# A change to a kernel

A Trainium2 kernel in raw Bass. Each change is traced through the code before it is run; then its result is given, and at the end why.

## The inputs

From the reference program:

~~~python
kernel_name = 'mk_adj_resnorm_d2_adj_r2_2bbd15'
~~~

The reference program's inputs, by name, type and shape:

~~~text
x: float32 [16, 512, 256]
adj: int32 [16, 512, 512]
L0_gnn_attn_w: float32 [3, 512]
L0_gnn_attn_b: float32 [3]
L0_gnn_W1: float32 [3, 256, 1024]
L0_gnn_b1: float32 [3, 1024]
L0_gnn_W2: float32 [3, 1024, 256]
L0_gnn_b2: float32 [3, 256]
L0_gnn_g1: float32 [3, 256]
L0_gnn_beta1: float32 [3, 256]
L0_gnn_g2: float32 [3, 256]
L0_gnn_beta2: float32 [3, 256]
L1_gnn_W_proj: float32 [256, 256]
L1_gnn_W_att: float32 [8, 64]
L1_gnn_b_att: float32 [8]
~~~

## The kernel

This version passes the check below. Parts that the changes do not touch are left out, as marked.

~~~python
from collections import defaultdict
from contextlib import ExitStack
import concourse.bass as bass
from concourse import mybir
F32 = mybir.dt.float32
BF16 = mybir.dt.bfloat16
I32 = mybir.dt.int32
ALU = mybir.AluOpType
ACT = mybir.ActivationFunctionType
AX = mybir.AxisListType
P = 128
GRAPHS, N, D = 16, 512, 256
LAYERS, FF, HEADS, HD = 3, 1024, 8, 32
T = N // P
DT = D // P
FT = FF // P
PAIRS = GRAPHS // 2
SLOTS = 2 * LAYERS
EPS = 1e-5
SLOPE = 0.2
BIG = float(2 ** 100)
LEAST = -3.0e38
BANKS = 2
PARTS = 2
# ... lines 25 to 34 stand in the diff
CONSTS = 13
class Counts:
    def __init__(self):
        self.n = defaultdict(int)
    def skip(self, name, k=1):
        self.n[name] += k
# ... lines 41 to 43 left out
    def due(self, name, k=1):
        self.n[name] += k
        return self.n[name] > 0
    def now(self, name):
        return self.n[name]
def unit_of(u):
    return u // SLOTS, u % SLOTS % 2, u % SLOTS // 2
def made(g):
    p, k = g // SLOTS - 1, g % SLOTS
    table = MADE_AT_LAST if p == PAIRS - 2 else MADE_IN_SLOT
    first = 2 * HEADS * p + sum(table[:k])
    return list(range(first, first + table[k])) if p >= 0 else []
def turned(g):
    return made(g - 1) if g else []
# ... lines 58 to 63 stand in the diff
def first_ends(g):
    p, k = g // SLOTS, g % SLOTS
    return 2 * p if k == SLOTS - 1 else 2 * p - 1 if k == 0 and p else None
def build(nc, x, adj, attn_w, attn_b, w1, b1, w2, b2, g1, beta1, g2, beta2, w_proj, w_att, b_att, out,
          scr_n, scr_t):
    ctx = ExitStack()
    with ctx:
        def sb(name, shape, dt=F32):
            return ctx.enter_context(nc.sbuf_tensor(name, shape, dt))
        def pb(name, shape, dt=F32):
            return ctx.enter_context(nc.psum_tensor(name, shape, dt))
# ... lines 75 to 81 left out
        g1_row = sb("g1_row", [P, LAYERS, D])
        g2_row = sb("g2_row", [P, LAYERS, D])
        be2_row = sb("be2_row", [P, LAYERS, D])
# ... lines 85 to 92 stand in the diff
        xs = [sb(f"xs{s}", [P, T, D + 1]) for s in range(2)]
        mask0 = [sb(f"mask0_{s}", [P, T, N], BF16) for s in range(2)]
        mask1 = [sb(f"mask1_{s}", [P, T, N], BF16) for s in range(2)]
# ... lines 96 to 99 left out
        y_att = sb("y_att", [P, T, D])
# ... lines 101 to 104 left out
        prob0 = sb("prob0", [P, T, N])
        prob1 = [sb(f"prob1_{i}", [P, T, N]) for i in range(RING)]
        junk = prob0[:].rearrange("p t (a d) -> p t a d", a=2)
        raw0 = sb("raw0", [P, 2, T])
        col0 = sb("col0", [P, T])
# ... lines 110 to 115 stand in the diff
        up0, low0 = sb("up0", [P, T]), sb("low0", [P, T])
        up1, low1 = sb("up1", [P, RING, T]), sb("low1", [P, RING, T])
# ... lines 118 to 124 left out
        b2_in = prob1[1][:].rearrange("p t n -> p (t n)")[:, 0:LAYERS * D]
        watt_in = prob1[2][:].rearrange("p t n -> p (t n)")[:, 0:2 * D]
        prod = prob1[2][:, 2, 0:D]
# ... lines 128 to 136 stand in the diff
        av1_h = av1[:].rearrange("p (t i k) -> p t i k", t=T, i=SIDE)
        ff1 = [ffn[0], av0[0], av0[1], ffn[1]]
        def xT(graph):
# ... lines 140 to 147 stand in the diff
        s_colT, s_cols = sem("colT"), sem("cols")
        s_xin = [sem("xin0"), sem("xin1")]
# ... lines 150 to 155 stand in the diff
        s_ve, s_rstd, s_shift = sem("ve"), sem("rstd"), [sem("shift0"), sem("shift1")]
        s_hn, s_hT, s_hTe, s_ff1, s_gelu = sem("hn"), sem("hT"), sem("hTe"), sem("ff1"), sem("gelu")
        s_ff2, s_ff2e, s_hmul, s_x = sem("ff2"), sem("ff2e"), sem("hmul"), sem("x")
        s_x1T, s_x1Te, s_proj, s_xpe = sem("x1T"), sem("x1Te"), sem("proj"), sem("xpe")
        s_x1, s_ends, s_out = sem("x1"), sem("ends"), sem("out")
# ... lines 161 to 166 stand in the diff
            return xin[s] if l == 0 else xs[s]
        def rows(table, l):
            return table[:, l, :].unsqueeze(1).broadcast_to([P, T, D])
        def ring(q):
            return prob1[q % RING]
# ... lines 172 to 174 left out
        def _(sp):
            def load_x(graph):
                sp.dma_start(xin[graph % 2][:, :, 0:D], nodes(x, graph)).then_inc(s_xin[graph % 2], 16)
            def load_adj(graph):
                sp.dma_start(adj_sb[:], nodes(adj, graph)).then_inc(s_adj, 16)
            def load_x0(graph):
                sp.dma_start(x0r[:], nodes(x, graph)).then_inc(s_x0, 16)
            def bcast(dst, src):
                sp.dma_start(dst, src.partition_broadcast(P)).then_inc(s_const, 16)
            def column(dst, src):
                sp.dma_start(dst, src).then_inc(s_const, 16)
            def rows_in(src, at, n):
                column(col_rows[at:at + n, :], src.rearrange("l (t p) -> (l t) p", p=P))
            def store_out(graph):
                sp.wait_ge(s_out, graph + 1)
                sp.dma_start(nodes(out, graph), o1[:]).then_inc(s_outst, 16)
# ... lines 191 to 205 left out
            for l in range(LAYERS):
                sp.dma_start(w1_sb[:, l], w1[l].rearrange("(t p) f -> p t f", p=P)).then_inc(s_wts, 16)
                sp.dma_start(w2_sb[:, l], w2[l].rearrange("(t p) f -> p t f", p=P)).then_inc(s_wts, 16)
            load_x(1)
# ... lines 210 to 245 stand in the diff
                pool.wait_ge(s_ve, c("ve"))
                nc.gpsimd.tensor_tensor(rstd[which][:], veps[which][:], mhalf[:], ALU.pow).then_inc(s_rstd, 1)
                if which not in (ATTENDED, RESIDUAL):
                    c.skip("rstd")
                else:
                    pool.wait_ge(s_rstd, c("rstd"))
                    nc.gpsimd.tensor_tensor(shift[which][:], nmean[which][:], rstd[which][:], ALU.mult).then_inc(s_shift[which], 1)
            inverse_deviation(ATTENDED)
# ... lines 254 to 269 stand in the diff
            c = Counts()
            act.wait_ge(s_colT, 1)
            nc.scalar.copy(cols[:], ffn[0][:, 0:COLS]).then_inc(s_cols, 1)
            act.wait_ge(s_cols, 1)
            c.skip("arg", -LINES)
            def straight(q, t):
                if t == 0:
                    act.wait_ge(s_nm, c("nm"))
# ... lines 278 to 284 stand in the diff
                nc.scalar.activation(dst[:, t, :], pT[t % BANKS][:], ACT.Exp).then_inc(s_prob, 1)
            def transposed(dt, l):
                act.wait_ge(s_hT, c("hT"))
                nc.scalar.activation(hT[:, dt, :], av0[dt][:], ACT.Identity, bias=be1_col[:, l, dt:dt + 1],
                                     scale=g1_col[:, l, dt:dt + 1]).then_inc(s_hTe, 1)
            def gelu(l, f):
                act.wait_ge(s_ff1, c("ff1"))
                nc.scalar.activation(G[:, f, :], ff1[f % len(ff1)][:], ACT.Gelu,
                                     bias=b1_col[:, l, f:f + 1]).then_inc(s_gelu, 1)
            def head_rows(q):
                act.wait_ge(s_av1, c("av1"))
                nc.scalar.copy(rows_of(q), av1[0:AT + HD + 1, :]).then_inc(s_oT, 1)
            def normalise(which, src, dst, done):
                act.wait_ge(s_shift[which], c(f"shift{which}"))
                for t in range(T):
                    last = nc.scalar.activation(dst[:, t, 0:D], src[:, t, :], ACT.Identity, bias=shift[which][:, t:t + 1],
                                                scale=rstd[which][:, t:t + 1])
                last.then_inc(done, 1)
            def first_network_out(graph):
                if graph > 1:
                    act.wait_ge(s_ends, graph - 1)
                normalise(RESIDUAL, x0r, l1x[graph % 2], s_x1)
            def state_out(graph, dt):
                act.wait_ge(s_x1T, c("x1T"))
                nc.scalar.copy(xT(graph)[:, dt, :], av1[:]).then_inc(s_x1Te, 1)
            def values_out(graph, t):
                s = graph % 2
# ... lines 312 to 317 stand in the diff
                probabilities(None, t)
            normalise(ATTENDED, y_att, xs[0], s_hn)
            for dt in range(DT):
                transposed(dt, 0)
            for g in range(UNITS):
                p, s, l = unit_of(g)
                _, s2, l2 = unit_of(g + 1)
                new, heads = made(g), turned(g)
                one, two, end = sides(heads)
                att = g + 1 < UNITS
                begin, ends = begun(g), first_ends(g)
                for f in range(FT):
                    if begin is not None:
                        if f < DT:
# ... lines 332 to 337 stand in the diff
                    straight(None, 1)
                if heads:
                    probabilities(heads[0], 0)
                    probabilities(heads[0], 1)
# ... lines 342 to 352 left out
                if ends is not None and ends % 2 == 0:
                    first_network_out(ends)
                if not att:
                    for dt in range(DT):
# ... lines 357 to 362 stand in the diff
                if one is not None and not att:
                    head_rows(one)
                for q in heads[1:2]:
                    for t in range(T):
# ... lines 367 to 375 left out
                for q in heads[2:3]:
                    probabilities(q, 1)
                if att:
                    for dt in range(DT):
                        transposed(dt, l2)
                for q in new[1:2]:
                    for t in range(T):
                        straight(q, t)
                for q in heads[2:3]:
                    probabilities(q, 2)
                    probabilities(q, 3)
# ... lines 387 to 421 stand in the diff
                for t in range(T):
                    last = v.bn_aggr(mv[:, t, :], stats[:, t, :])
                last.then_inc(s_dch, 1)
                dve.wait_ge(s_dch, c("dch"))
# ... lines 426 to 433 left out
            def make_masks(s):
# ... lines 435 to 437 left out
                v.tensor_scalar(mask0[s][:], adj_sb[:], 0.0, -BIG, ALU.is_le, ALU.mult).then_inc(s_dch, 1)
                dve.wait_ge(s_dch, c("dch"))
# ... lines 440 to 442 left out
                dve.wait_ge(s_dch, c("dch"))
# ... lines 444 to 447 left out
                last.then_inc(s_masks, 1)
                dve.wait_ge(s_masks, c("masks"))
                v.tensor_scalar(own[s][:], own[s][:], 0.0, -BIG, ALU.is_le, ALU.mult).then_inc(s_dch, 1)
                dve.wait_ge(s_dch, c("dch"))
            def keep_masks(s):
                v.tensor_copy(mask1[s][:], mask0[s][:]).then_inc(s_dch, 1)
                dve.wait_ge(s_dch, c("dch"))
# ... lines 455 to 458 left out
                dve.wait_ge(s_dch, c("dch"))
            def scores(s, l):
                if l == 0:
                    dve.wait_ge(s_xin[s], c(f"xin{s}", 16))
                for a in range(2):
                    for t in range(T):
                        last = v.tensor_tensor_reduce(out=junk[:, t, a, :], in0=state(s, l)[:, t, 0:D], in1=aw_row[:, l, a, :],
                                                      scale=1.0, scalar=0.0, op0=ALU.mult, op1=ALU.add,
                                                      accum_out=raw0[:, a, t:t + 1])
                last.then_inc(s_st, 1)
# ... lines 469 to 479 stand in the diff
                dve.wait_ge(s_dch, c("dch"))
                v.tensor_tensor(up, s, nm[:], ALU.add)
                v.scalar_tensor_tensor(low, s, SLOPE, nm[:], ALU.mult, ALU.add).then_inc(s_nm, 1)
                dve.wait_ge(s_nm, c("nm"))
            def first_targets(s):
# ... lines 485 to 504 stand in the diff
                    head_targets(q, t)
                head_maxima(q)
# ... lines 507 to 513 stand in the diff
                v.reciprocal(rec0[:, t:t + 1], bank[:, D:D + 1]).then_inc(s_dch, 1)
                dve.wait_ge(s_dch, c("dch"))
                v.scalar_tensor_tensor(y_att[:, t, :], bank[:, 0:D], rec0[:, t:t + 1], state(s, l)[:, t, 0:D], ALU.mult,
                                       ALU.add).then_inc(s_av0e, 1)
# ... lines 518 to 543 left out
            def fed_forward(s, part):
# ... lines 545 to 549 left out
                v.tensor_tensor(y, ffn[part][:].rearrange("p (t d) -> p t d", d=D), y, ALU.add).then_inc(s_ff2e, 1)
            def layer_ends(s, l):
                dve.wait_ge(s_ff2e, c("ff2e", PARTS))
                statistics(FED, xs[s])
                for t in range(T):
                    last = v.scalar_tensor_tensor(xs[s][:, t, 0:D], xs[s][:, t, 0:D], mv[:, t, 0:1], g2_row[:, l, :],
                                                  ALU.subtract, ALU.mult)
                last.then_inc(s_dch, 1)
                dve.wait_ge(s_dch, c("dch"))
                dve.wait_ge(s_rstd, c("rstd"))
                for t in range(T):
                    last = v.scalar_tensor_tensor(xs[s][:, t, 0:D], xs[s][:, t, 0:D], rstd[FED][:, t:t + 1],
                                                  be2_row[:, l, :], ALU.mult, ALU.add)
                last.then_inc(s_x, 1)
                dve.wait_ge(s_x, c("x"))
            def first_network_ends(graph):
                dve.wait_ge(s_x0, 16 * (graph + 1))
                v.tensor_tensor(x0r[:], xs[graph % 2][:, :, 0:D], x0r[:], ALU.add).then_inc(s_dch, 1)
                dve.wait_ge(s_dch, c("dch"))
                statistics(RESIDUAL, x0r)
                c.skip("rstd")
# ... lines 571 to 576 stand in the diff
            def heads_out(q):
                h, graph = q % HEADS, q // HEADS
                dve.wait_ge(s_back, c("back"))
                v.reciprocal(rec[:], av1_h[:, :, :, HD]).then_inc(s_dch, 1)
                dve.wait_ge(s_dch, c("dch"))
                if h == 0 and graph:
                    dve.wait_ge(s_outst, 16 * graph)
                v.tensor_tensor(o1[:, :, h * HD:(h + SIDE) * HD].rearrange("p t (i k) -> p t i k", i=SIDE),
                                av1_h[:, :, :, 0:HD], rec[:].unsqueeze(3).broadcast_to([P, T, SIDE, HD]),
                                ALU.mult).then_inc(s_av1e, 1)
            def ends_with(q):
                return (q + SIDE) % HEADS == 0
            def graph_sum(graph):
                dve.wait_ge(s_av1e, (graph + 1) * HEADS // SIDE)
                v.scalar_tensor_tensor(o1[:], o1[:], 0.0, l1x[graph % 2][:], ALU.max, ALU.add).then_inc(s_ends, 1)
                dve.wait_ge(s_ends, graph + 1)
                statistics(LAST, o1)
            def graph_out():
                dve.wait_ge(s_rstd, c("rstd"))
                for t in range(T):
                    last = v.tensor_scalar(o1[:, t, :], o1[:, t, :], mv[:, t, 0:1], rstd[LAST][:, t:t + 1],
                                           ALU.subtract, ALU.mult)
                last.then_inc(s_out, 1)
            for b in xin + xs:
                v.memset(b[:, :, D:D + 1], 1.0)
# ... lines 602 to 608 stand in the diff
            products = prod.rearrange("p (h k) -> p h k", h=HEADS)
            for dt in range(DT):
                for a in range(2):
                    v.tensor_tensor(products, wp_sb[:, dt, 0:D].rearrange("p (h k) -> p h k", h=HEADS),
                                    watt[:, :, a, :], ALU.mult).then_inc(s_dch, 1)
                    dve.wait_ge(s_dch, c("dch"))
                    v.tensor_reduce(wp_sb[:, dt, D + a * HEADS:D + (a + 1) * HEADS], products, AX.X, ALU.add).then_inc(s_dch, 1)
                    dve.wait_ge(s_dch, c("dch"))
# ... lines 617 to 628 stand in the diff
            for t in range(T):
# ... lines 630 to 632 left out
            held = []
            for g in range(UNITS):
                (p, s, l), (_, s2, l2) = unit_of(g), unit_of(g + 1)
                k = g % SLOTS
                att = g + 1 < UNITS
                new = made(g)
                one, two, end = sides(turned(g))
                begin, ends = begun(g), first_ends(g)
# ... lines 641 to 645 left out
                if att:
# ... lines 647 to 665 stand in the diff
                    attention(s2, l2, *new[1:2])
                for i, q in enumerate(new[:-1]):
# ... lines 668 to 681 left out
                if k >= SLOTS - 2:
                    keep_masks(k - SLOTS + 2)
                    if p < PAIRS - 1:
# ... lines 685 to 722 stand in the diff
        @block.tensor
        def _(pe):
# ... lines 725 to 728 left out
            te = nc.tensor
            c.skip("prob", -BANKS)
            prob_at, arg_at = {}, {}
            at = T
            for g in range(UNITS):
# ... lines 734 to 740 stand in the diff
            spent, opened, turning = [0], [0], [0]
            def spread(row, col):
                for t in range(T):
                    last = te.transpose(row[:, t * P:(t + 1) * P], col[:, t:t + 1].broadcast_to([P, P]), ident[:])
                return last
            def first_target_row():
# ... lines 747 to 758 stand in the diff
                    pe.wait_ge(s_prob, c.now("prob"))
# ... lines 760 to 763 left out
            def attend(s, l, u, t):
# ... lines 765 to 767 left out
                if c.due("av0e"):
                    pe.wait_ge(s_av0e, c.now("av0e"))
# ... lines 770 to 772 left out
                last.then_inc(s_av0, 1)
# ... lines 774 to 780 stand in the diff
                    for i in range(SIDE):
                        last = te.matmul(av1[i * AT:i * AT + HD + 1, :], xp[q // HEADS % 2][:, j, q % HEADS + i, :],
# ... lines 783 to 797 left out
            def first_product(l, f):
                if f == 0:
                    pe.wait_ge(s_hTe, c("hTe", DT))
                if f in (0, len(ff1) - 1):
                    if c.due("ff2e"):
                        pe.wait_ge(s_ff2e, c.now("ff2e"))
# ... lines 804 to 809 left out
            def second_product(l, n):
                t, quarter = n // 4, n % 4
                if n in (0, 3):
# ... lines 813 to 819 stand in the diff
                if at + D == T // PARTS * D and quarter == 3:
                    last.then_inc(s_ff2, 1)
            def state_in(graph, dt):
                if dt == 0:
                    pe.wait_ge(s_x1, graph + 1)
                    if spent[0]:
                        pe.wait_ge(s_av1e, spent[0])
                else:
                    pe.wait_ge(s_x1Te, DT * graph + dt)
                turning[0] += 1
                for t in range(T):
                    last = te.transpose(av1[:, t * P:(t + 1) * P], l1x[graph % 2][:, t, dt * P:(dt + 1) * P], ident[:])
                last.then_inc(s_x1T, 1)
            def project(graph, t):
                if t == 0:
                    pe.wait_ge(s_x1Te, DT * graph + DT)
                    if spent[0]:
                        pe.wait_ge(s_av1e, spent[0])
                    opened[0] += 1
                else:
                    pe.wait_ge(s_xpe, T * graph + t)
                for dt in range(DT):
# ... lines 842 to 847 stand in the diff
                between(0)
                turn(unit, 1, prob0)
# ... lines 850 to 861 stand in the diff
            attention(0, 0, 0, lambda i: None)
            for dt in range(DT):
# ... lines 864 to 866 left out
            pe.wait_ge(s_wts, 16 * 2 * LAYERS)
            for g in range(UNITS):
                (_, s, l), (_, s2, l2) = unit_of(g), unit_of(g + 1)
                new, heads = made(g), turned(g)
                one, two, end = sides(heads)
# ... lines 872 to 881 stand in the diff
                        second_product(l, 4 + dt)
                    for t in range(T):
# ... lines 884 to 895 stand in the diff
                for t in range(T):
                    for q in heads[:1]:
                        if t == 2:
                            second_product(l, t)
# ... lines 900 to 907 stand in the diff
                    last_graph_begins()
                if one is not None:
                    attend_heads(one)
                for t in range(T):
                    for q in heads[1:2]:
                        turn(q, t, ring(q))
                    if att or t >= DT:
# ... lines 915 to 924 stand in the diff
                    second_product(l, 10 + t)
                    if t == 0 and two is not None:
                        attend_heads(two)
                    if t == 1 and att:
                        for dt in range(DT):
# ... lines 930 to 961 stand in the diff
_INS = ["x", "adj", "L0_gnn_attn_w", "L0_gnn_attn_b", "L0_gnn_W1", "L0_gnn_b1", "L0_gnn_W2", "L0_gnn_b2",
# ... lines 963 to 979 left out
~~~

## The check

Each version is built for the chip and then run in the instruction-level simulator with its race detector on. The run must end, and the outputs must be finite and agree with the reference within bounds. A version can fail by a data race, a semaphore race, a deadlock, NaN or inf, wrong values, a read of memory that it has not written, or a refusal by the build. The simulator fills memory that was never written with NaN and refuses most reads of bytes that still belong to an earlier tile.

## Change 1, to the kernel above

~~~diff
--- before.py
+++ after.py
@@ -25,10 +25,11 @@
 SIDE = 2
 AT = P // SIDE
 RING = 6
-LINES = 4
+LINES = 3
+ROWS = 2
 UNITS = PAIRS * SLOTS
 MADE_IN_SLOT = [3, 3, 3, 3, 2, 2]
-MADE_AT_LAST = [3, 3, 3, 4, 3, 0]
+MADE_AT_LAST = [3, 3, 3, 3, 3, 1]
 LAST_HEADS = (PAIRS - 1) * 2 * HEADS
 ATTENDED, RESIDUAL, FED, LAST = range(4)
 COLS = LAYERS * (2 * DT + FT)
@@ -58,6 +59,9 @@
 def sides(heads):
     ends = [h - 1 if h % SIDE else None for h in heads] + 4 * [None]
     return ends[0], ends[1], ends[2] if ends[2] is not None else ends[3]
+def ended(g):
+    spent = [two for two in sides(turned(g - 1)) if two is not None and (two + SIDE) % HEADS == 0] if g else []
+    return spent[0] // HEADS if spent else None
 def begun(g):
     p, k = g // SLOTS - 1, g % SLOTS
     return None if p < 0 else {0: 2 * p, 2: 2 * p + 1}.get(k)
@@ -85,8 +89,8 @@
         aw_row = sb("aw_row", [P, LAYERS, 2, D])
         ab_row = sb("ab_row", [P, LAYERS])
         ba_row = sb("ba_row", [P, HEADS])
-        bias = sb("bias", [P, LAYERS, D], BF16)
-        ones_b = sb("ones_b", [P, P], BF16)
+        bias = sb("bias", [P, D], BF16)
+        select = sb("select", [P, LAYERS], BF16)
         ident = sb("ident", [P, P])
         mhalf = sb("mhalf", [P, T])
         xin = [sb(f"xin{s}", [P, T, D + 1]) for s in range(2)]
@@ -110,6 +114,7 @@
         raw1 = [sb(f"raw1_{s}", [P, T, 2 * HEADS]) for s in range(2)]
         s1 = [sb(f"s1_{s}", [P, T, HEADS]) for s in range(2)]
         line = sb("line", [P, LINES, N])
+        trow1 = sb("trow1", [P, ROWS, N])
         mx = sb("mx", [P, T])
         zneg = sb("zneg", [P, T])
         nm = sb("nm", [P, T])
@@ -128,9 +133,8 @@
         col_rows = prob1[3][0:COLS, 0, 0:P]
         piece = [prob1[4][:].rearrange("p t n -> p (t n)")[:, i * LAYERS * D // 2:(i + 1) * LAYERS * D // 2].bitcast(BF16)
                  for i in range(3)]
-        bias_flat = bias[:].rearrange("p l d -> p (l d)")
         ffn = [pb(f"ffn{i}", [P, N]) for i in range(BANKS)]
-        trow = pb("trow", [P, N])
+        trow0 = pb("trow", [P, N])
         pT = [pb(f"pT{i}", [P, N]) for i in range(BANKS)]
         av0 = [pb(f"av0_{i}", [P, N]) for i in range(BANKS)]
         av1 = pb("av1", [P, N])
@@ -140,8 +144,14 @@
             h = graph * HEADS
             if graph == GRAPHS - 1:
                 return hT
-            free = h - 1 if graph % 2 else h + 1 if graph == GRAPHS - 2 else h + 3
-            return ring(free)[:, 0:DT, :]
+            return ring(room(graph))[:, 0:DT, :]
+        def targets_of(graph):
+            if graph == GRAPHS - 1:
+                return y_att[0:HEADS, 0:DT, :].rearrange("p t n -> p (t n)")
+            return ring(room(graph))[0:HEADS, DT, :]
+        def room(graph):
+            h = graph * HEADS
+            return h - 1 if graph % 2 else h + 1 if graph == GRAPHS - 2 else h + 3
         def sem(name):
             return ctx.enter_context(nc.semaphore(name))
         s_const, s_wts, s_setup, s_init, s_idn = sem("const"), sem("wts"), sem("setup"), sem("init"), sem("idn")
@@ -150,6 +160,7 @@
         s_x0, s_adj, s_outst = sem("x0"), sem("adj"), sem("outst")
         s_masks = sem("masks")
         s_st, s_trow, s_mt, s_nm = sem("st"), sem("trow"), sem("mt"), sem("nm")
+        s_rowsT, s_rows, s_rowst, s_trow1, s_mt1 = sem("rowsT"), sem("rows"), sem("rowst"), sem("trow1"), sem("mt1")
         s_line, s_arg, s_pt, s_prob = sem("line"), sem("arg"), sem("pt"), sem("prob")
         s_av0, s_av0e = sem("av0"), sem("av0e")
         s_av1, s_oT, s_back, s_av1e = sem("av1"), sem("oT"), sem("back"), sem("av1e")
@@ -161,6 +172,7 @@
         s_dch = sem("dch")
         s_passed = sem("passed")
         block = ctx.enter_context(nc.Block())
+        rows_dram = nc.dram_tensor("rows_dram", (GRAPHS, HEADS, N), F32, kind="Internal").ap()
         def nodes(dram, graph):
             return dram.rearrange("g (t p) d -> g p t d", p=P)[graph]
         def state(s, l):
@@ -210,36 +222,67 @@
             sp.wait_ge(s_masks, 1)
             load_adj(1)
             load_x0(0)
-            for p in range(PAIRS):
+            def store_rows(graph):
+                sp.wait_ge(s_rows, graph + 1)
+                sp.dma_start(rows_dram[graph], targets_of(graph)).then_inc(s_rowst, 16)
+                sp.wait_ge(s_rowst, 16 * (graph + 1))
+            def load_row(q):
+                if q >= ROWS:
+                    sp.wait_ge(s_mt1, q - ROWS + 1)
+                sp.dma_start(trow1[:, q % ROWS, :],
+                             rows_dram[q // HEADS, q % HEADS].partition_broadcast(P)).then_inc(s_trow1, 16)
+            def load_rows(heads):
+                for q in heads:
+                    if (q + ROWS) // HEADS == q // HEADS:
+                        load_row(q + ROWS)
+            def first_rows(graph):
+                store_rows(graph)
+                for q in range(graph * HEADS, graph * HEADS + ROWS):
+                    load_row(q)
+            for g in range(UNITS):
+                p, k = g // SLOTS, g % SLOTS
                 last = p == PAIRS - 1
-                if not last:
+                new = made(g)
+                if k == 0 and not last:
                     sp.wait_ge(s_masks, 2 * p + 2)
                     load_adj(2 * p + 2)
                     sp.wait_ge(s_av0e, (SLOTS * p + 1) * T)
                     load_x(2 * p + 2)
+                if begun(g) is not None and begun(g) % 2 == 0:
+                    first_rows(begun(g))
+                load_rows(new[:1])
+                if ended(g) is not None:
+                    store_out(ended(g))
+                if begun(g) is not None and begun(g) % 2:
+                    first_rows(begun(g))
+                load_rows(new[1:2])
+                if k == 0 and not last:
                     sp.wait_ge(s_av0e, (SLOTS * p + 2) * T)
                     load_x(2 * p + 3)
-                if p > 1:
-                    store_out(2 * p - 3)
-                if p:
+                if k == SLOTS - 2 and not last:
+                    sp.wait_ge(s_masks, 2 * p + 3)
+                    load_adj(2 * p + 3)
+                load_rows(new[2:])
+                if k == 1 and p:
                     sp.wait_ge(s_x1, 2 * p)
                     load_x0(2 * p)
-                    store_out(2 * p - 2)
-                if not last:
-                    sp.wait_ge(s_masks, 2 * p + 3)
-                    load_adj(2 * p + 3)
-                sp.wait_ge(s_x1, 2 * p + 1)
-                load_x0(2 * p + 1)
-            for graph in range(GRAPHS - 3, GRAPHS):
-                store_out(graph)
+                if k == SLOTS - 1:
+                    sp.wait_ge(s_x1, 2 * p + 1)
+                    load_x0(2 * p + 1)
+            first_rows(GRAPHS - 2)
+            store_out(GRAPHS - 3)
+            load_rows(range(LAST_HEADS, LAST_HEADS + ROWS))
+            first_rows(GRAPHS - 1)
+            load_rows(range(LAST_HEADS + ROWS, GRAPHS * HEADS))
+            store_out(GRAPHS - 2)
+            store_out(GRAPHS - 1)
             sp.wait_ge(s_outst, 16 * GRAPHS)
         @block.gpsimd
         def _(pool):
             c = Counts()
             nc.gpsimd.memset(ident[:], 0.0).then_inc(s_idn, 1)
-            nc.gpsimd.memset(ones_b[:], 1.0).then_inc(s_idn, 1)
             nc.gpsimd.memset(mhalf[:], -0.5).then_inc(s_idn, 1)
-            pool.wait_ge(s_idn, 3)
+            pool.wait_ge(s_idn, 2)
             nc.gpsimd.affine_select(out=ident[:], in_=ident[:], compare_op=ALU.not_equal, fill=1.0, base=0,
                                     pattern=[[-1, P]], channel_multiplier=1).then_inc(s_idn, 1)
             def inverse_deviation(which):
@@ -254,16 +297,17 @@
             for g in range(UNITS):
                 if g:
                     inverse_deviation(FED)
-                if first_ends(g) is not None:
+                if g + 1 == UNITS:
+                    inverse_deviation(RESIDUAL)
+                if ended(g) is not None:
+                    inverse_deviation(LAST)
+                if first_ends(g) is not None and g + 1 < UNITS:
                     inverse_deviation(RESIDUAL)
                 if g + 1 < UNITS:
                     inverse_deviation(ATTENDED)
-                for two in sides(turned(g)):
-                    if two is not None and (two + SIDE) % HEADS == 0:
-                        inverse_deviation(LAST)
             inverse_deviation(FED)
             inverse_deviation(RESIDUAL)
-            for graph in range(GRAPHS - 2, GRAPHS):
+            for graph in range(GRAPHS - 3, GRAPHS):
                 inverse_deviation(LAST)
         @block.scalar
         def _(act):
@@ -278,7 +322,8 @@
                 if c.due("arg"):
                     act.wait_ge(s_arg, c.now("arg"))
                 src, low = (prob0, low0[:, t:t + 1]) if q is None else (ring(q), low1[:, q % RING, t:t + 1])
-                nc.scalar.activation(line[:, t % LINES, :], src[:, t, :], ACT.Identity, bias=low, scale=SLOPE).then_inc(s_line, 1)
+                c.skip("straight")
+                nc.scalar.activation(line[:, c.now("straight") % LINES, :], src[:, t, :], ACT.Identity, bias=low, scale=SLOPE).then_inc(s_line, 1)
             def probabilities(q, t):
                 act.wait_ge(s_pt, c("pt"))
                 dst = prob0 if q is None else ring(q)
@@ -312,6 +357,9 @@
                 act.wait_ge(s_proj, c("proj"))
                 nc.scalar.copy(xp[s][:, t, :, 0:HD], av1[:, 0:D].rearrange("p (h k) -> p h k", h=HEADS))
                 nc.scalar.copy(raw1[s][:, t, :], av1[:, D:D + 2 * HEADS]).then_inc(s_xpe, 1)
+            def targets_out(graph):
+                act.wait_ge(s_rowsT, graph + 1)
+                nc.scalar.copy(targets_of(graph), av1[0:HEADS, :]).then_inc(s_rows, 1)
             for t in range(T):
                 straight(None, t)
             for t in range(T):
@@ -332,6 +380,8 @@
                             state_out(begin, f)
                         elif f < DT + T:
                             values_out(begin, f - DT)
+                        elif f == DT + T:
+                            targets_out(begin)
                     gelu(l, f)
                 if att:
                     straight(None, 0)
@@ -357,6 +407,7 @@
                         state_out(GRAPHS - 2, dt)
                     for t in range(T):
                         values_out(GRAPHS - 2, t)
+                    targets_out(GRAPHS - 2)
                 for q in new[:1]:
                     for t in range(T):
                         straight(q, t)
@@ -387,35 +438,35 @@
                 for q in heads[3:]:
                     for t in range(T):
                         probabilities(q, t)
-                if not att:
-                    for t in range(T):
-                        straight(LAST_HEADS, t)
                 for q in new[2:]:
                     for t in range(T):
                         straight(q, t)
                 if end is not None:
                     head_rows(end)
-                if ends is not None and ends % 2:
-                    first_network_out(ends)
-            for h in range(LAST_HEADS, GRAPHS * HEADS):
+                if g and first_ends(g - 1) is not None and first_ends(g - 1) % 2:
+                    first_network_out(first_ends(g - 1))
+            for h in range(LAST_HEADS - 1, GRAPHS * HEADS):
                 n = h - LAST_HEADS
-                if n == 2:
-                    first_network_out(GRAPHS - 1)
                 for t in range(T):
                     if h + 1 < GRAPHS * HEADS:
                         straight(h + 1, t)
                     probabilities(h, t)
-                    if n == 3 and t % 2:
-                        state_out(GRAPHS - 1, t // 2)
-                    if n == 5:
+                    if n == 2 and t < DT:
+                        state_out(GRAPHS - 1, t)
+                    if n == 3:
                         values_out(GRAPHS - 1, t)
-                    if n and h % SIDE == 0 and t == 1:
+                    if h % SIDE == 0 and t == (1 if n != 2 else 2):
                         head_rows(h - SIDE)
+                if n == 1:
+                    first_network_out(GRAPHS - 1)
+                if n == 3:
+                    targets_out(GRAPHS - 1)
             head_rows(GRAPHS * HEADS - SIDE)
         @block.vector
         def _(dve):
             c = Counts()
             v = nc.vector
+            at = [0]
             def aggregate(which):
                 dve.wait_ge(s_dch, c("dch"))
                 dve.sem_inc(s_passed, 1)
@@ -469,11 +520,10 @@
                 dve.wait_ge(s_st, c("st"))
                 v.tensor_scalar(col0[:], raw0[:, 0, :], ab_row[:, l:l + 1], None, ALU.add).then_inc(s_dch, 1)
                 dve.wait_ge(s_dch, c("dch"))
-            def masked_targets(out_, mask, t):
-                return v.tensor_tensor_reduce(out=out_[:, t, :], in0=trow[:], in1=mask[:, t, :], scale=1.0, scalar=LEAST,
+            def masked_targets(out_, targets, mask, t):
+                return v.tensor_tensor_reduce(out=out_[:, t, :], in0=targets, in1=mask[:, t, :], scale=1.0, scalar=LEAST,
                                               op0=ALU.add, op1=ALU.max, accum_out=mx[:, t:t + 1])
             def maxima(s, up, low):
-                dve.wait_ge(s_mt, c("mt"))
                 v.scalar_tensor_tensor(zneg[:], mx[:], -1.0, s, ALU.mult, ALU.subtract).then_inc(s_dch, 1)
                 dve.wait_ge(s_dch, c("dch"))
                 v.scalar_tensor_tensor(nm[:], zneg[:], SLOPE, zneg[:], ALU.mult, ALU.min).then_inc(s_dch, 1)
@@ -485,20 +535,22 @@
                 dve.wait_ge(s_trow, c("trow"))
                 dve.sem_inc(s_passed, 1)
                 for t in range(T):
-                    last = masked_targets(prob0, mask0[s], t)
+                    last = masked_targets(prob0, trow0[:], mask0[s], t)
                 last.then_inc(s_mt, 1)
+                dve.wait_ge(s_mt, c("mt"))
                 maxima(col0[:], up0[:], low0[:])
             def head_targets(q, t):
                 if t == 0:
-                    dve.wait_ge(s_trow, c("trow"))
+                    dve.wait_ge(s_trow1, 16 * (q + 1))
                     if q >= RING:
                         before = q - RING
                         dve.wait_ge(s_back if before % SIDE else s_av1, before // SIDE + 1)
                     dve.sem_inc(s_passed, 1)
-                last = masked_targets(ring(q), mask1[q // HEADS % 2], t)
+                last = masked_targets(ring(q), trow1[:, q % ROWS, :], mask1[q // HEADS % 2], t)
                 if t == T - 1:
-                    last.then_inc(s_mt, 1)
+                    last.then_inc(s_mt1, 1)
             def head_maxima(q):
+                dve.wait_ge(s_mt1, q + 1)
                 maxima(s1[q // HEADS % 2][:, :, q % HEADS], up1[:, q % RING, :], low1[:, q % RING, :])
             def head_line(q):
                 for t in range(T):
@@ -507,7 +559,8 @@
             def exponents(q, t):
                 dve.wait_ge(s_line, c("line"))
                 m, up = (prob0[:, t, :], up0[:, t:t + 1]) if q is None else (ring(q)[:, t, :], up1[:, q % RING, t:t + 1])
-                v.scalar_tensor_tensor(m, m, up, line[:, t % LINES, :], ALU.add, ALU.max).then_inc(s_arg, 1)
+                at[0] += 1
+                v.scalar_tensor_tensor(m, m, up, line[:, at[0] % LINES, :], ALU.add, ALU.max).then_inc(s_arg, 1)
             def attended(s, l, t):
                 bank = av0[t % BANKS]
                 dve.wait_ge(s_av0, c("av0"))
@@ -571,6 +624,7 @@
             def graph_begins(graph):
                 s = graph % 2
                 dve.wait_ge(s_xpe, T * (graph + 1))
+                dve.wait_ge(s_rowst, 16 * (graph + 1))
                 v.tensor_tensor(s1[s][:], raw1[s][:, :, 0:HEADS], ba_row[:].unsqueeze(1).broadcast_to([P, T, HEADS]),
                                 ALU.add).then_inc(s_dch, 1)
                 dve.wait_ge(s_dch, c("dch"))
@@ -602,7 +656,7 @@
             for b in xp:
                 v.memset(b[:, :, :, HD:HD + 1], 1.0)
             v.memset(bias[:], 0.0).then_inc(s_init, 1)
-            dve.wait_ge(s_idn, 4)
+            dve.wait_ge(s_idn, 3)
             make_masks(0)
             dve.wait_ge(s_const, 16 * CONSTS)
             watt = watt_in.rearrange("p (h a k) -> p h a k", h=HEADS, a=2)
@@ -617,12 +671,18 @@
             v.tensor_tensor(be1_in, be1_in, b2_in, ALU.add).then_inc(s_dch, 1)
             dve.wait_ge(s_dch, c("dch"))
             dve.wait_ge(s_init, 1)
+            for l in range(LAYERS):
+                last = v.tensor_reduce(select[:, l:l + 1], ident[:, 3 * l:3 * l + 3], AX.X, ALU.max)
+            last.then_inc(s_dch, 1)
+            dve.wait_ge(s_dch, c("dch"))
             for i in range(3):
                 v.tensor_copy(piece[i], be1_in).then_inc(s_dch, 1)
                 dve.wait_ge(s_dch, c("dch"))
                 v.tensor_tensor(be1_in, be1_in, piece[i], ALU.subtract)
-                v.scalar_tensor_tensor(bias_flat, piece[i], ident[:, i:i + 1], bias_flat, ALU.mult, ALU.add).then_inc(s_dch, 1)
-                dve.wait_ge(s_dch, c("dch"))
+                for l in range(LAYERS):
+                    v.scalar_tensor_tensor(bias[:], piece[i][:, l * D:(l + 1) * D], ident[:, 3 * l + i:3 * l + i + 1], bias[:],
+                                           ALU.mult, ALU.add).then_inc(s_dch, 1)
+                    dve.wait_ge(s_dch, c("dch"))
             dve.sem_inc(s_setup, 1)
             scores(0, 0)
             first_targets(0)
@@ -647,19 +707,28 @@
                     first_targets(s2)
                 else:
                     first_network_ends(ends)
+                done = ended(g)
+                if done is not None:
+                    graph_sum(done)
                 for q in held:
                     for t in range(T):
                         exponents(q, t)
+                if done is not None:
+                    graph_out()
                 held = new[-1:]
-                if begin is not None:
-                    graph_begins(begin)
-                for t in range(T):
-                    for q in new[:1]:
+                soon = new[:1] if begin is None or begin % 2 else []
+                for t in range(T):
+                    for q in soon:
                         head_targets(q, t)
                     if att:
                         exponents(None, t)
+                for q in soon:
+                    head_maxima(q)
+                if begin is not None:
+                    graph_begins(begin)
                 for q in new[:1]:
-                    head_maxima(q)
+                    if not soon:
+                        head_line(q)
                 if att:
                     if ends is not None:
                         first_network_ends(ends)
@@ -685,38 +754,33 @@
                         make_masks(k - SLOTS + 2)
                 if two is not None:
                     heads_out(two)
-                    if ends_with(two):
-                        graph_sum(two // HEADS)
-                        graph_out()
                 if not att:
                     graph_begins(GRAPHS - 2)
                     head_line(LAST_HEADS)
-                    head_line(LAST_HEADS + 1)
                 fed_forward(s, 1)
                 if end is not None:
                     heads_out(end)
-                    if ends_with(end):
-                        graph_sum(end // HEADS)
-                        graph_out()
-            for h in range(LAST_HEADS, GRAPHS * HEADS):
+            for h in range(LAST_HEADS - 1, GRAPHS * HEADS):
                 n = h - LAST_HEADS
+                done = h % SIDE and ends_with(h - 1 - SIDE)
                 for t in range(T):
                     exponents(h, t)
                     if h + 2 < GRAPHS * HEADS:
                         head_targets(h + 2, t)
-                    if t == 1 and n > SIDE and h % SIDE:
+                    if t == 1 and n > 0 and h % SIDE:
                         heads_out(h - 1 - SIDE)
+                        if done:
+                            graph_sum((h - 1 - SIDE) // HEADS)
                 if h + 2 < GRAPHS * HEADS:
                     head_maxima(h + 2)
+                if n > 0 and done:
+                    graph_out()
+                if n == -1:
+                    layer_ends(1, LAYERS - 1)
                 if n == 0:
-                    layer_ends(1, LAYERS - 1)
-                if n == 1:
                     first_network_ends(GRAPHS - 1)
-                if n == 5:
+                if n == 4:
                     graph_begins(GRAPHS - 1)
-                if n > SIDE and h % SIDE and ends_with(h - 1 - SIDE):
-                    graph_sum(GRAPHS - 2)
-                    graph_out()
             heads_out(GRAPHS * HEADS - SIDE)
             graph_sum(GRAPHS - 1)
             graph_out()
@@ -734,7 +798,7 @@
                 for unit in made(g - 1)[-1:] + [("x", g + 1)] * (g + 1 < UNITS) + made(g)[:-1]:
                     arg_at[unit] = at
                     at += T
-            for q in range(LAST_HEADS, GRAPHS * HEADS):
+            for q in range(LAST_HEADS - 1, GRAPHS * HEADS):
                 arg_at[q] = at
                 at += T
             arg_at["x", 0] = 0
@@ -747,12 +811,7 @@
                 pe.wait_ge(s_st, c("st"))
                 if c.due("mt"):
                     pe.wait_ge(s_mt, c.now("mt"))
-                spread(trow, raw0[:, 1, :]).then_inc(s_trow, 1)
-            def target_row(q):
-                pe.wait_ge(s_xpe, T * (q // HEADS + 1))
-                if c.due("mt"):
-                    pe.wait_ge(s_mt, c.now("mt"))
-                spread(trow, raw1[q // HEADS % 2][:, :, HEADS + q % HEADS]).then_inc(s_trow, 1)
+                spread(trow0, raw0[:, 1, :]).then_inc(s_trow, 1)
             def turn(q, t, src):
                 pe.wait_ge(s_arg, arg_at[q] + t + 1)
                 if c.due("prob"):
@@ -774,7 +833,7 @@
             def attend_heads(q):
                 pe.wait_ge(s_prob, prob_at[q + 1, T - 1])
                 pe.wait_ge(s_x1Te, turning[0])
-                pe.wait_ge(s_xpe, T * opened[0])
+                pe.wait_ge(s_rows, opened[0])
                 if spent[0]:
                     pe.wait_ge(s_av1e, spent[0])
                 for j in range(T):
@@ -813,7 +872,7 @@
                     pe.wait_ge(s_gelu, c("gelu", 2))
                 part, at = t // (T // PARTS), t % (T // PARTS) * D
                 if quarter == 0:
-                    te.matmul(ffn[part][:, at:at + D], ones_b[:], bias[:, l, :], start=True, stop=False)
+                    te.matmul(ffn[part][:, at:at + D], select[:, l:l + 1].broadcast_to([P, P]), bias[:], start=True, stop=False)
                 for f in range(quarter * FT // 4, (quarter + 1) * FT // 4):
                     last = te.matmul(ffn[part][:, at:at + D], G[:, f, t * P:(t + 1) * P], w2_sb[:, l, f, :],
                                      start=False, stop=f == FT - 1)
@@ -842,6 +901,11 @@
                     last = te.matmul(av1[:, 0:D + 2 * HEADS], xT(graph)[:, dt, t * P:(t + 1) * P], wp_sb[:, dt, :],
                                      start=dt == 0, stop=dt == DT - 1)
                 last.then_inc(s_proj, 1)
+            def targets_in(graph):
+                pe.wait_ge(s_xpe, T * (graph + 1))
+                for t in range(T):
+                    last = te.transpose(av1[0:HEADS, t * P:(t + 1) * P], raw1[graph % 2][:, t, HEADS:2 * HEADS], ident[:])
+                last.then_inc(s_rowsT, 1)
             def attention(s, l, u, between):
                 unit = ("x", u)
                 turn(unit, 0, prob0)
@@ -850,12 +914,11 @@
                 attend(s, l, u, 0)
                 turn(unit, 2, prob0)
                 attend(s, l, u, 1)
-                between(1)
                 turn(unit, 3, prob0)
                 attend(s, l, u, 2)
-                between(2)
+                between(1)
                 attend(s, l, u, 3)
-            pe.wait_ge(s_idn, 4)
+            pe.wait_ge(s_idn, 3)
             pe.wait_ge(s_const, 16 * CONSTS)
             te.transpose(ffn[0][:, 0:COLS], col_rows, ident[0:COLS, 0:COLS]).then_inc(s_colT, 1)
             first_target_row()
@@ -872,10 +935,7 @@
                 att = g + 1 < UNITS
                 begin = begun(g)
                 def between(i):
-                    if i != 1:
-                        second_product(l, 4 + i // 2)
-                    elif len(new) > 1:
-                        target_row(new[1])
+                    second_product(l, 4 + i)
                 def last_graph_begins():
                     for dt in range(DT):
                         state_in(GRAPHS - 2, dt)
@@ -884,12 +944,15 @@
                         project(GRAPHS - 2, t)
                         if t < DT:
                             second_product(l, 6 + t)
+                    targets_in(GRAPHS - 2)
                 for f in range(FT):
                     if begin is not None:
                         if f < DT:
                             state_in(begin, f)
                         elif f < DT + T:
                             project(begin, f - DT)
+                        elif f == DT + T:
+                            targets_in(begin)
                     if f == FT - 3 and att:
                         first_target_row()
                     first_product(l, f)
@@ -900,8 +963,6 @@
                         turn(q, t, ring(q))
                     if t != 2 or not heads:
                         second_product(l, t)
-                    if t == 0 and new:
-                        target_row(new[0])
                 if att:
                     attention(s2, l2, g + 1, between)
                 else:
@@ -915,10 +976,6 @@
                         second_product(l, 6 + t)
                 if one is not None:
                     heads_back(one)
-                if len(new) > 2:
-                    target_row(new[2])
-                if not att:
-                    target_row(LAST_HEADS)
                 for t in range(T):
                     for q in heads[2:3]:
                         turn(q, t, ring(q))
@@ -930,32 +987,28 @@
                             transpose_state(s2, dt)
                     if t == 1 and two is not None:
                         heads_back(two)
-                if len(new) > 3:
-                    target_row(new[3])
                 for q in heads[3:]:
                     for t in range(T):
                         turn(q, t, ring(q))
-                if not att:
-                    target_row(LAST_HEADS + 1)
                 second_product(l, 14)
                 if end is not None:
                     attend_heads(end)
                 second_product(l, 15)
                 if end is not None:
                     heads_back(end)
-            for h in range(LAST_HEADS, GRAPHS * HEADS):
+            for h in range(LAST_HEADS - 1, GRAPHS * HEADS):
                 n = h - LAST_HEADS
-                if h + 2 < GRAPHS * HEADS:
-                    target_row(h + 2)
                 for t in range(T):
                     turn(h, t, ring(h))
-                    if n == 3 and t % 2:
-                        state_in(GRAPHS - 1, t // 2)
-                    if n == 5:
+                    if n == 2 and t < DT:
+                        state_in(GRAPHS - 1, t)
+                    if n == 3:
                         project(GRAPHS - 1, t)
-                    if n and h % SIDE == 0 and t == 1:
+                    if h % SIDE == 0 and t == (1 if n != 2 else 2):
                         attend_heads(h - SIDE)
-                if n and h % SIDE == 0:
+                if n == 3:
+                    targets_in(GRAPHS - 1)
+                if h % SIDE == 0:
                     heads_back(h - SIDE)
             attend_heads(GRAPHS * HEADS - SIDE)
             heads_back(GRAPHS * HEADS - SIDE)
~~~

### Trace

1. The diff, hunk by hunk.
 - Constants: `LINES` 4 to 3, `ROWS = 2`, `MADE_AT_LAST` ends 3, 1.
 - `ended(g)` is new.
 - `bias` shrinks to [P, D], `ones_b` goes, `select` [P, 3] bf16 comes, `trow1` [P, 2, 512] comes.
 - PSUM `trow` is named `trow0`; `targets_of` and `room` place target rows in a ring slot or `y_att`.
 - New semaphores `s_rowsT, s_rows, s_rowst, s_trow1, s_mt1`; internal DRAM tensor `rows_dram`.
 - SP: loop per unit, with stores and broadcast loads of rows.
 - Pool: `ones_b` memset gone, count 2 then 3; order of RESIDUAL and LAST moved.
 - ACT: `line` slot from a running count, `targets_out`, moved `first_network_out`, tail from `LAST_HEADS - 1`.
 - DVE: `line` slot from `at[0]`, targets read from `trow1`, `graph_sum`/`graph_out` moved into the next unit, bias folded by layer.
 - PE: `target_row` gone, `targets_in` added, `between` renumbered, bias matmul by `select`.

2. Setup. Does each wait on `s_idn` match? Two memsets give 2, `pool.wait_ge(s_idn, 2)` precedes `affine_select`, which gives 3; DVE and PE wait for 3. `select` is the max of `ident[:, 3l:3l+3]`, so column l is 1 on partitions 3l to 3l+2. `bias` holds piece i of layer l on partition 3l+i and zero elsewhere. With `select[:, l:l+1].broadcast_to([P, P])` stationary, the product sums the three pieces of layer l on every row. For l = 2 the partitions are 6, 7, 8. That closes on values.

3. Space. `trow1` adds 4096 bytes per partition and `select` 6; `line` loses 2048, `bias` 1024, `ones_b` 256. The growth is about 774 bytes. The full total cannot be formed from the printed lines.

4. Target rows. `targets_in` transposes `raw1[..., HEADS:2*HEADS]`, [128, 8], into `av1[0:8, ...]` after `s_xpe` reaches T*(graph+1). `targets_out` copies after `s_rowsT`, `store_rows` waits `s_rows`, and SP waits `s_rowst` before the first `load_row`. The Trainium skill says a DMA that reads what an earlier DMA wrote must wait on the first one's completion semaphore; `sp.wait_ge(s_rowst, 16 * (graph + 1))` does so. DVE waits `s_trow1 >= 16*(q+1)`, yet two loads may share that semaphore in flight: `first_rows` issues q = 0 and q = 1 back to back. The skill warns that a later DMA's partial increments can fill such a count. That is a possible fault, to be ranked later.

5. Line slots. Do writer and reader agree on the index? ACT: `c.skip("straight")` then `c.now("straight") % LINES`, giving 1, 2, 0. DVE: `at[0] += 1` then `at[0] % LINES`, giving 1, 2, 0. They agree as long as both engines take units in one order. `arg_at` lists that order: last of made(g-1), then ("x", g+1), then made(g)[:-1].

6. Reuse waits on `line`. `c.skip("arg", -LINES)` starts the count at -3 and `due` returns true from the fourth call, so the Nth `straight` waits `s_arg >= N - 3`. Only `exponents` increments `s_arg`. The first unit: N = 4 waits for 1, which DVE supplies without needing line 4. That trip closes.

7. Can a whole head still be written ahead? In unit g, ACT runs `for q in new[2:]: for t in range(T): straight(q, t)`, four lines for the last head, which DVE keeps in `held = new[-1:]` and consumes only in unit g+1. Count at unit 6: preparation plus units 0 to 5 make 28 calls; ("x", 7) is 29 to 32; made(6) = [0, 1, 2], so head 0 is 33 to 36, head 1 is 37 to 40, head 2 is 41 to 44. Call 44, `straight(2, 3)`, now waits for `s_arg >= 41`. Value 41 is `exponents(2, 0)`, in agreement with `arg_at[2]` = 40. With four slots it waited for 40, which is `exponents(1, 3)` inside unit 6. So ACT now stands in unit 6 until DVE reaches the `for q in held` loop of unit 7.

8. What does DVE need before that loop? In unit 7 `first_targets(s2)` precedes it and waits `s_trow`. PE issues `first_target_row()` at `f == FT - 3`, that is f = 5, after `first_product(l, 4)`. That product overwrites `ff1[0]`, which holds f = 0 until `gelu(l, 0)` of unit 7 reads it. ACT reaches that gelu only after call 44. The wait inside `first_product` for that reuse lies in left-out lines 804 to 809, so this path rests partly on them; a second path is tested.

9. Unit 8, supposing it were reached. made(7) = [3, 4, 5], so turned(8) = [3, 4, 5], and `sides` gives 2, None, 4: `end` = 4. made(8) = [6, 7, 8]. ACT writes four lines of head 8, the fourth waiting for `exponents(8, 0)`, and only afterwards runs `head_rows(end)`. DVE at the end of unit 8 runs `heads_out(end)`, which waits `s_back`. `s_back` comes from PE's `heads_back(4)`, which turns the rows that `head_rows(4)` copies and signals by `s_oT`. `exponents(8, 0)` is in DVE's unit 9, after `heads_out(4)` in program order. The skill states that ACT and DVE queues are strict FIFO, so neither can pass its blocked instruction. The cycle is ACT call for (8, 3), DVE `exponents(8, 0)`, DVE `heads_out(4)`, PE `heads_back(4)`, ACT `head_rows(4)`, which stands behind the first.

10. Slots with two heads. `new[1:2]` is written even earlier, before `probabilities(q, 2)` of heads[2:3]; its fourth line holds those back too. PE's `attend_heads(end)` waits on `s_prob`, and `second_product(l, 15)` stands behind it, while DVE's `fed_forward(s, 1)` must have that product. The same hold recurs there. In the last unit, made(47) is the single head 111, whose fourth line waits for the tail's first `exponents`.

11. Remaining places, briefly. `graph_sum(done)` and `inverse_deviation(LAST)` moved in the same order on DVE and Pool: FED, then LAST, then the others in most units. `load_row(q)` waits `s_mt1 >= q - 1`, which covers the last reader of its slot. `first_network_out` for odd graphs moved one unit on, still behind the stalled `straight`.

12. Weighing. The count on `s_trow1` and the unknown space total are only possible faults. The three-slot `line` against four lines written a unit ahead is met on every schedule, already at head 2 in units 6 and 7, and at the latest in unit 8. No data error is needed before it. The forecast is that the run stops with ACT, DVE and PE waiting on each other.

Verdict before the run: it deadlocks (chance of passing: 6 in 100).

### Result

The version failed with a semaphore race.

~~~text
SemaphoreRace: DVE (I-6454) waits for semaphore $120 trow1 >= 16, which can be met by SP (I-94) (incremented it to 16) and also by SP (I-95) (incremented it to 32): on hardware the wait may pass after either.
~~~

## Trying a fix

Step 4 found this. I-94 and I-95 are likely the loads of rows 0 and 1 in `first_rows(0)`; both raise `s_trow1` ($120), so DVE's wait for 16 can pass on mixed partial increments. Each of the two `trow1` slots needs its own semaphore and its own count.

~~~diff
--- before.py
+++ after.py
@@ -161,5 +161,6 @@
         s_masks = sem("masks")
         s_st, s_trow, s_mt, s_nm = sem("st"), sem("trow"), sem("mt"), sem("nm")
-        s_rowsT, s_rows, s_rowst, s_trow1, s_mt1 = sem("rowsT"), sem("rows"), sem("rowst"), sem("trow1"), sem("mt1")
+        s_rowsT, s_rows, s_rowst, s_mt1 = sem("rowsT"), sem("rows"), sem("rowst"), sem("mt1")
+        s_trow1 = [sem(f"trow1_{i}") for i in range(ROWS)]
         s_line, s_arg, s_pt, s_prob = sem("line"), sem("arg"), sem("pt"), sem("prob")
         s_av0, s_av0e = sem("av0"), sem("av0e")
@@ -231,5 +232,5 @@
                     sp.wait_ge(s_mt1, q - ROWS + 1)
                 sp.dma_start(trow1[:, q % ROWS, :],
-                             rows_dram[q // HEADS, q % HEADS].partition_broadcast(P)).then_inc(s_trow1, 16)
+                             rows_dram[q // HEADS, q % HEADS].partition_broadcast(P)).then_inc(s_trow1[q % ROWS], 16)
             def load_rows(heads):
                 for q in heads:
@@ -542,5 +543,5 @@
             def head_targets(q, t):
                 if t == 0:
-                    dve.wait_ge(s_trow1, 16 * (q + 1))
+                    dve.wait_ge(s_trow1[q % ROWS], 16 * (q // ROWS + 1))
                     if q >= RING:
                         before = q - RING
~~~

Row q is load q // ROWS + 1 of its slot, and the next load there waits for `s_mt1` from the targets of q, which follow DVE's wait, so no two loads share a count. One semaphore is added. The deadlock of steps 7 to 9 remains, since `LINES` is still 3, and SP's tail also puts `store_out(GRAPHS - 3)` before the load of row 114. The next stop is probably there. Chance of passing: 4 in 100.

The patched version deadlocked.

~~~text
DeadlockException: Deadlock detected!
simulate(): machine quiescent with 35 timeline(s) still parked — deadlock:
  core 0 I-105: parked on SemWait { wait: SyncWait { sync_type: semaphore, id: 120, ant_name: Some("mt1"), wait_mode: sem_ge_imm, wait_value: Some(4), wait_reg: None }, receive_overhead_ns: 0 }
  core 0 I-1261: parked on SemWait { wait: SyncWait { sync_type: semaphore, id: 124, ant_name: Some("arg"), wait_mode: sem_ge_imm, wait_value: Some(41), wait_reg: None }, receive_overhead_ns: 8 }
  core 0 I-1263: parked on DeviceAcquire { device: Engine { engine: Activation, component: WAIT_STAGE }, role: OTHER, parts: DeviceParts { mask: 65535, mode: 0 } }
  core 0 I-1265: parked on DeviceAcquire { device: Engine { engine: Activation, component: WAIT_STAGE }, role: OTHER, parts: DeviceParts { mask: 65535, mode: 0 } }
[cut]
~~~

### A second try, on top of the first

The first cause held: the race is gone, and the deadlock that it hid shows. I-1261 waits for `arg` 41, the count of step 7: `straight(2, 3)` needs `exponents(2, 0)` of the next unit. I-105 waits for `mt1` 4, likely `load_row(5)` behind head 3. A head written a unit ahead needs `LINES = 4`; `ROWS = 1` pays those 2048 bytes. The same kind of cycle stands in SP's tail: `store_out(GRAPHS - 3)` waits for DVE's `graph_out` after head 113, but DVE needs row 114 at head 112. `first_rows(GRAPHS - 1)` stands before row 116, and `store_out(GRAPHS - 2)` after rows that DVE reads only once `heads_out(120)` has that store. Loads and stores must follow DVE's order.

~~~diff
--- before.py
+++ after.py
@@ -26,6 +26,6 @@
 AT = P // SIDE
 RING = 6
-LINES = 3
-ROWS = 2
+LINES = 4
+ROWS = 1
 UNITS = PAIRS * SLOTS
 MADE_IN_SLOT = [3, 3, 3, 3, 2, 2]
@@ -272,9 +272,11 @@
                     load_x0(2 * p + 1)
             first_rows(GRAPHS - 2)
+            load_rows(range(LAST_HEADS, LAST_HEADS + 3))
             store_out(GRAPHS - 3)
-            load_rows(range(LAST_HEADS, LAST_HEADS + ROWS))
+            load_rows(range(LAST_HEADS + 3, LAST_HEADS + HEADS))
             first_rows(GRAPHS - 1)
-            load_rows(range(LAST_HEADS + ROWS, GRAPHS * HEADS))
+            load_rows(range(LAST_HEADS + HEADS, LAST_HEADS + HEADS + 3))
             store_out(GRAPHS - 2)
+            load_rows(range(LAST_HEADS + HEADS + 3, GRAPHS * HEADS))
             store_out(GRAPHS - 1)
             sp.wait_ge(s_outst, 16 * GRAPHS)
~~~

The fourth line of a head again waits only for the head before it. `line` and `trow1` together keep the size that was just built. With one row slot each load waits for the previous head's targets, which DVE reaches without it. In the tail rows 115 and 123 are loaded before the stores of graphs 13 and 14. The risk lies in the left-out orders and in a fault further on, such as a race in the moved stages. Chance of passing: 60 in 100.

The patched version passed the check.

The first try's run tested the separate semaphores alone and the race was gone; the `line` slots and SP's tail were tested only together, by the pass. It cures the faults but over-orders: `ROWS = 1` gives up the load of the next row while the present one is read, and `LINES = 4` takes back the smaller `line`. "needs `LINES = 4`" is too strong: the held head's fourth `straight` could follow the next unit's `gelu` loop or, for head 111, open the tail; the argument for it rests partly on left-out lines. With one slot the per-slot list separates nothing.

## Why change 1 failed

The rule that decides the race is in the Trainium skill's DMA page: the semaphore counts up to 16 engines that finish independently, so a count reached with two DMAs in flight does not show that the first has landed. Issue order on SP does not order completion. Before the change the target rows came from PE, with no DMA to wait for. A chip could be harmed too: the skill reports partitions read stale in that situation on trn2, here row 0 of `trow1` entering `masked_targets` unfinished.

The second fault follows another rule: an in-order engine must not wait for a step that another engine reaches only after work queued behind that wait. Four slots let ACT write a whole held head once DVE had consumed the unit before it in `arg_at`. Three make its last line wait for that head's own first `exponents`, a unit later. SP's tail breaks the same rule with stores and row loads.

Not run on a chip.

The trace in hindsight. Step 4 reached the cause of the reported failure, quoting `16*(q+1)` and the two loads back to back, but called it "a possible fault", and step 12 ranked it below the deadlock. The checker refuses a wait that an uncounted increment can meet, unless that increment is ordered after the wait or after the increments that the wait counted; the second load here is ordered after neither. The first such wait is in DVE's unit 6, through `head_line(q)`, whereas the hold of step 7 needs `exponents(2, 0)` in unit 7. So the verdict named the wrong failure for this version.

The deadlock itself was real. With the race mended, the first try stopped at the `s_arg` count that step 7 had worked out. The unit 8 cycle of step 9 holds on recount, but the run stopped before it.

Step 11 passed over SP's tail, where stores and row loads stand in an order that DVE cannot follow. The second try mended it by recount; no run reached that block before it was mended.

To carry over. When a change issues several DMA loads on one semaphore, list those that can be in flight at each wait. If a later load, ordered neither after the wait nor after the completion of the loads that the wait counts, can supply the count, it is a certain semaphore race for the checker, and it must be placed in program order against any deadlock found later. Once it is mended, that deadlock still has to be mended too.
